# A change to a kernel

A Trainium2 kernel in Tile for eight cores. Each change is traced through the code before it is run; then its result is given, and at the end why.

## The inputs

From the reference program:

~~~python
kernel_name = 'mk_flamingo_gated_d1_seqx_r4_95759a'
_drawn_inputs = setup_float32
def setup_float32(seed: int=0):
    np.random.seed(seed)
    _w = jnp.asarray
    def _rec_inputs():
        import jax
        import jax.numpy as jnp
        _rk = jax.random.key(0)
        x = 7.22e-05 + 1 * jax.random.normal(jax.random.fold_in(_rk, 1), (16, 128, 512), jnp.float32)
        _lenS = 128 - jax.random.randint(jax.random.fold_in(_rk, 7), (16,), 0, max(1, 128 // 4) + 1, jnp.int32)
        _lenS2 = 128 - jax.random.randint(jax.random.fold_in(_rk, 8), (16,), 0, max(1, 128 // 4) + 1, jnp.int32)
        _ctx_2048P = jax.random.normal(jax.random.fold_in(_rk, 11), (16, 16, 512), jnp.float32)
        _ctx_2048c = jax.random.dirichlet(jax.random.fold_in(_rk, 511), 0.3 * jnp.ones((16,), jnp.float32), (16, 128))
        _ctx_2048t = jnp.einsum('bsk,bkd->bsd', _ctx_2048c, _ctx_2048P)
        _ctx_2048t = _ctx_2048t * jax.lax.rsqrt(jnp.mean(jnp.square(_ctx_2048t)) + 1e-12) * 0.953939
        ctx_2048 = 4.13588e-05 + 0.999923 * (_ctx_2048t + 0.3 * jax.random.normal(jax.random.fold_in(_rk, 611), (16, 128, 512), jnp.float32))
        _g = jax.random.normal(jax.random.fold_in(_rk, 9001), (2, 1), jnp.float32)
        _g = jnp.sign(_g) * jnp.maximum(jnp.abs(_g), 1.0) + (_g == 0) * 1.0
        g_xattn = _g[0]
        g_ffn = _g[1]
        return (x, ctx_2048, g_xattn, g_ffn)
    x, ctx_2048, g_xattn, g_ffn = _rec_inputs()
    def _L0_xattn_setup():
        import jax, jax.numpy as jnp
        import numpy as np
        N_HEAD = 8
        key = jax.random.key(0)
        k1, k2, k3 = jax.random.split(key, 3)
        b, d, m = (4, 256, 512)
        c, n = (256, 512)
        q = jax.random.normal(k1, (b, d, m), dtype=jnp.float32)
        k = jax.random.normal(k2, (d // d * b, d, n), dtype=jnp.float32).reshape(b, d, n)
        v = jax.random.normal(k3, (b, c, n), dtype=jnp.float32)
        return {'q': q, 'k': k, 'v': v}
    _L0_xattn_all = _L0_xattn_setup()
    _L0_xattn_in = {k: v for k, v in _L0_xattn_all.items() if k in ()}
    del _L0_xattn_all
    def _L0_ffn_setup():
        import jax, jax.numpy as jnp
        import numpy as np
        B, S, H, E = (4, 512, 512, 8)
        key = jax.random.key(0)
        k_x, k_wg, k_w, k_b = jax.random.split(key, 4)
        x = jax.random.normal(k_x, (B, S, H), dtype=jnp.float32)
        wg = jax.random.normal(k_wg, (H, E), dtype=jnp.float32) * (1.0 / np.sqrt(H))
        W = jax.random.normal(k_w, (E, H, H), dtype=jnp.float32) * (1.0 / np.sqrt(H))
        b = jax.random.normal(k_b, (E, H), dtype=jnp.float32) * 0.01
        return {'x': x, 'wg': wg, 'W': W, 'b': b}
    _L0_ffn_all = _L0_ffn_setup()
    _L0_ffn_in = {k: v for k, v in _L0_ffn_all.items() if k in ('wg', 'W', 'b')}
    del _L0_ffn_all
    return {'x': x, 'ctx_2048': ctx_2048, 'g_xattn': g_xattn, 'g_ffn': g_ffn, 'L0_ffn_wg': _L0_ffn_in['wg'], 'L0_ffn_W': _L0_ffn_in['W'], 'L0_ffn_b': _L0_ffn_in['b']}
def setup_float32(seed=0):
    import zlib
    import numpy as np
    out = dict(_drawn_inputs(seed))
    spreads = {}
    factors = {'L0_ffn_b': 8.0}
    for name, (base, spread) in spreads.items():
        noise = np.random.default_rng([zlib.crc32(name.encode()), seed]).standard_normal(out[name].shape)
        drawn = base * np.exp(spread * noise) if base else spread * noise
        out[name] = jnp.asarray(drawn.astype(out[name].dtype))
    for name, factor in factors.items():
        out[name] = (out[name] * factor).astype(out[name].dtype)
    return out
def setup_inputs():
    return {k: jnp.asarray(v).astype(jnp.bfloat16) for k, v in setup_float32(0).items()}
~~~

## The kernel

This version passes the check below.

~~~python
import concourse.bass as bass
from concourse import mybir
from concourse.masks import make_identity
ALU = mybir.AluOpType
ACTF = mybir.ActivationFunctionType
AX = mybir.AxisListType
BF = mybir.dt.bfloat16
F32 = mybir.dt.float32
U32 = mybir.dt.uint32
GROUPS = [list(range(8))]
SHARD = ("core_a", "core_b", "hbm")
def input_shard_spec():
    return {
        "x": (SHARD, None, None),
        "ctx_2048": (SHARD, None, None),
        "L0_ffn_W": (SHARD, None, None),
    }
def kernel(tc, ins, outs):
    nc = tc.nc
    x, ctx = ins["x"], ins["ctx_2048"]
    W, wg, bias = ins["L0_ffn_W"], ins["L0_ffn_wg"], ins["L0_ffn_b"]
    gx, gf = ins["g_xattn"], ins["g_ffn"]
    out = outs[0]
    V, G, S, T = nc.vector, nc.gpsimd, nc.scalar, nc.tensor
    with (
        tc.sbuf_pool(name="const", bufs=1) as cp,
        tc.sbuf_pool(name="work", bufs=2) as wp,
        tc.sbuf_pool(name="probs", bufs=3) as pp,
        tc.psum_pool(name="ps_s", bufs=2) as pss,
        tc.psum_pool(name="ps_a", bufs=1) as psa,
        tc.psum_pool(name="ps_x", bufs=1) as psx,
    ):
        x0 = [cp.tile([128, 512], BF, name=f"x0{b}") for b in range(2)]
        kk = [cp.tile([128, 512], BF, name=f"kk{b}") for b in range(2)]
        wsb = cp.tile([128, 4, 512], BF, name="wsb")
        wgs = cp.tile([128, 4, 8], BF, name="wgs")
        bsb = cp.tile([40, 512], BF, name="bsb")
        th_in = cp.tile([128, 2], BF, name="th_in")
        th = cp.tile([128, 2], F32, name="th")
        nc.sync.dma_start(out=x0[0][:], in_=x[0])
        S.dma_start(out=kk[0][:], in_=ctx[0])
        nc.sync.dma_start(out=wsb[:], in_=W[0].rearrange("(c p) h -> p c h", p=128))
        S.dma_start(out=x0[1][:], in_=x[1])
        S.dma_start(out=kk[1][:], in_=ctx[1])
        nc.sync.dma_start(out=wgs[:], in_=wg.rearrange("(c p) e -> p c e", p=128))
        nc.sync.dma_start(out=bsb[32:40, :], in_=bias[:, :])
        nc.sync.dma_start(out=th_in[:, 0:1], in_=gx[None, :].to_broadcast([128, 1]))
        xT = [cp.tile([128, 4, 128], BF, name=f"xT{b}") for b in range(2)]
        vT = [cp.tile([128, 4, 8, 17], BF, name=f"vT{b}") for b in range(2)]
        qh = [[cp.tile([128, 512], BF, name=f"qh{b}{h}") for h in range(8)] for b in range(2)]
        dummy = cp.tile([128, 1], F32, name="dummy")
        wm = cp.tile([128, 512], BF, name="wm")
        hidx = cp.tile([128, 8], mybir.dt.int32, name="hidx")
        hshr = cp.tile([128, 8], mybir.dt.int32, name="hshr")
        hmask = cp.tile([128, 8], F32, name="hmask")
        nhalf = cp.tile([128, 1], F32, name="nhalf")
        ident = cp.tile([128, 128], BF, name="ident")
        avg = cp.tile([128, 128], BF, name="avg")
        iota8 = cp.tile([128, 8], F32, name="iota8")
        def consts():
            V.memset(dummy[:], 0.0)
            S.activation(dummy[:], dummy[:], ACTF.Exp)
            V.memset(wm[:], 0.0)
            G.iota(hidx[:], pattern=[[-16, 8]], base=0, channel_multiplier=1)
            G.memset(nhalf[:], -0.5)
            make_identity(nc, ident[:])
            for b in range(2):
                V.memset(vT[b][:, :, :, 16:17], 1.0)
            V.memset(avg[:], 1.0 / 512)
            V.tensor_scalar(hshr[:], hidx[:], 4, None, ALU.arith_shift_right)
            V.tensor_scalar(hmask[:], hshr[:], 0, None, ALU.is_equal)
        def consts2():
            G.iota(
                iota8[:], pattern=[[1, 8]], base=0, channel_multiplier=0, allow_small_or_imprecise_dtypes=True
            )
            G.dma_start(out=th_in[:, 1:2], in_=gf[None, :].to_broadcast([128, 1]))
        def rstd_of(dst, var_ap, n):
            ve = wp.tile([128, 1], F32, name="ve")
            V.tensor_scalar(ve[:n], var_ap, 1e-5, None, ALU.add)
            G.tensor_tensor(dst, ve[:n], nhalf[:n], ALU.pow)
        stat = {}
        def prep(b):
            st = wp.tile([128, 6], F32, name="bnst")
            V.bn_stats(st[:], x0[b][:])
            ag = cp.tile([128, 2], F32, name=f"bnag{b}")
            V.bn_aggr(ag[:], st[:])
            rs = wp.tile([128, 1], F32, name="rs")
            rstd_of(rs[:], ag[:, 1:2], 128)
            rm = cp.tile([128, 8], F32, name=f"rm{b}")
            V.tensor_scalar(rm[:], hmask[:], rs[:], None, ALU.mult)
            stat[b] = (ag, rm)
        def prep_q(b, h):
            ag, rm = stat[b]
            V.tensor_scalar(qh[b][h][:], x0[b][:], ag[:, 0:1], rm[:, h : h + 1], ALU.subtract, ALU.mult)
        def tr_v(b):
            tv = psx.tile([128, 4, 128], BF, name="xx")
            for c in range(4):
                T.transpose(tv[:, c], kk[b][:, c * 128 : (c + 1) * 128], ident[:])
            V.tensor_copy(vT[b][:, :, :, 0:16], tv[:].rearrange("p c (h r) -> p c h r", h=8))
        def tr_x(b):
            tx = psx.tile([128, 4, 128], BF, name="xx")
            for c in range(4):
                T.transpose(tx[:, c], x0[b][:, c * 128 : (c + 1) * 128], ident[:])
            V.tensor_copy(xT[b][:], tx[:])
        wT = cp.tile([128, 4, 512], BF, name="wT")
        wall = cp.tile([128, 8, 2048], BF, name="wall")
        def w_tr(c):
            tw = psx.tile([128, 512], BF, name="xx")
            for o in range(4):
                T.transpose(tw[:, o * 128 : (o + 1) * 128], wsb[:, o, c * 128 : (c + 1) * 128], ident[:])
            V.tensor_copy(wT[:, c], tw[:])
        def w_gather():
            with tc.collective(replica_groups=GROUPS, shared_outs=[wall[:]], sems=1) as cc:
                inc = cc.remote_dma_broadcast_einops(
                    wall[:], wT[:].rearrange("p c o -> p (c o)"), remote_sem=cc.sems[0], repeat="R p f -> S p R f"
                )
                cc.wait_inc(cc.sems[0], inc, acquire=[wall[:]])
        items = [(g, j, c) for g in range(4) for j in range(4) for c in range(4)]
        units, i = [], 0
        while i < 64:
            units.append(items[i : i + 3])
            i += 3
        acc = {}
        def qk_exp(u):
            its = units[u]
            n = 3
            sp = pss.tile([128, n, 512], F32, name="s")
            for k, (g, j, c) in enumerate(its):
                b, h = g // 2, g % 2 * 4 + j
                T.matmul(
                    sp[:, k], lhsT=kk[b][:, c * 128 : (c + 1) * 128], rhs=qh[b][h][:], start=True, stop=True,
                )
            pr = pp.tile([128, n, 512], BF, name="p")
            S.activation(pr[:, : len(its)], sp[:, : len(its)], ACTF.Exp, scale=0.25)
            return pr
        def pv(pr, k, g, j, c):
            b, h = g // 2, g % 2 * 4 + j
            if c == 0 and j == 0:
                acc[g] = psa.tile([128, 4, 4, 17], F32, name="acc")
            for mc in range(4):
                T.matmul(
                    acc[g][:, mc, j], lhsT=pr[:, k, mc * 128 : (mc + 1) * 128], rhs=vT[b][:, c, h],
                    start=(c == 0 and j == 0 and mc == 0), stop=(c == 3 and j == 3 and mc == 3),
                    skip_group_check=True,
                )
        def act_tiles(nm, dt):
            return [cp.tile([128, 4, 128], dt, name=f"{nm}{b}") for b in range(2)]
        x1T, x1b = act_tiles("x1T", F32), act_tiles("x1b", BF)
        xh, xl, sq = act_tiles("xh", BF), act_tiles("xl", BF), act_tiles("sq", BF)
        def part(t, p):
            return t[:, :, 64 * p : 64 * p + 64].rearrange("p a (j r) -> p a j r", j=4)
        def post_attn(g):
            b, p = g // 2, g % 2
            a = acc[g]
            rec = wp.tile([128, 4, 4], F32, name="rec")
            V.reciprocal(rec[:], a[:, :, :, 16])
            at = wp.tile([128, 4, 4, 16], F32, name="at")
            V.scalar_tensor_tensor(
                at[:].rearrange("p a j r -> p (a j) r"), a[:, :, :, 0:16].rearrange("p a j r -> p (a j) r"),
                th[:, 0:1], rec[:].rearrange("p a j -> p (a j)").unsqueeze(2).to_broadcast([128, 16, 16]),
                ALU.mult, ALU.mult,
            )
            V.tensor_tensor(part(x1T[b], p), at[:], part(xT[b], p), ALU.add)
            V.tensor_copy(part(x1b[b], p), part(x1T[b], p))
        def center(g):
            b, p = g // 2, g % 2
            m = psx.tile([128, 4, 16], F32, name="xx")
            for mc in range(4):
                T.matmul(m[:], lhsT=avg[:], rhs=part(x1b[b], p)[:, mc], start=mc == 0, stop=mc == 3)
            xc = wp.tile([128, 4, 4, 16], F32, name="xc")
            V.tensor_tensor(xc[:], part(x1T[b], p), m[:].unsqueeze(1).to_broadcast([128, 4, 4, 16]), ALU.subtract)
            V.tensor_copy(part(xh[b], p), xc[:])
            V.tensor_tensor(part(xl[b], p), xc[:], part(xh[b], p), ALU.subtract)
            V.tensor_tensor(part(sq[b], p), part(xh[b], p), part(xh[b], p), ALU.mult)
        def ffn(b):
            n = 128
            tail = b == 1
            center(2 * b + 1)
            yield 120, 1900 + 300 * tail, False
            lg = psx.tile([n, 9], F32, name="xx")
            for mc in range(4):
                T.matmul(lg[:, 8:9], lhsT=sq[b][:, mc], rhs=avg[:, 0:1], start=mc == 0, stop=False, skip_group_check=True)
                T.matmul(lg[:, 0:8], lhsT=xh[b][:, mc], rhs=wgs[:, mc], start=False, stop=False, skip_group_check=True)
            for mc in range(4):
                T.matmul(lg[:, 0:8], lhsT=xl[b][:, mc], rhs=wgs[:, mc], start=False, stop=mc == 3, skip_group_check=True)
            rs = wp.tile([n, 1], F32, name="rs2")
            rstd_of(rs[:], lg[:, 8:9], n)
            ls = wp.tile([n, 8], F32, name="ls")
            V.tensor_copy(ls[:], lg[:, 0:8])
            mx = wp.tile([n, 8], F32, name="mx")
            V.max(mx[:], ls[:])
            nm = wp.tile([n, 1], F32, name="nm")
            V.tensor_scalar(nm[:], mx[:, 0:1], rs[:], -1.0, ALU.mult, ALU.mult)
            mi = wp.tile([n, 8], U32, name="mi")
            V.max_index(mi[:], mx[:], ls[:])
            mif = wp.tile([n, 1], F32, name="mif")
            V.tensor_copy(mif[:], mi[:, 0:1])
            oh = wp.tile([n, 8], F32, name="oh")
            V.tensor_scalar(oh[:], iota8[:n], mif[:], th[:n, 1:2], ALU.is_equal, ALU.mult)
            yield 220, 1300, ACTS
            ex = wp.tile([n, 8], F32, name="ex")
            sm = wp.tile([n, 1], F32, name="sm")
            S.activation(ex[:], ls[:], ACTF.Exp, bias=nm[:], scale=rs[:], accum_out=sm[:])
            rc = wp.tile([n, 1], F32, name="rc")
            V.reciprocal(rc[:], sm[:])
            cc = wp.tile([n, 40], BF, name="cc")
            V.memset(cc[:, 8:32], 0.0)
            V.tensor_scalar(cc[:, 0:8], oh[:], rc[:], rs[:], ALU.mult, ALU.mult)
            V.tensor_scalar(cc[:, 32:40], oh[:], rc[:], None, ALU.mult)
            yield 0, 1500, False
            xm = wp.tile([128, 8, 4, n], BF, name="xm")
            def masks(h):
                mp = psx.tile([128, 4, n], F32, name="xx")
                for e in range(4):
                    T.matmul(
                        mp[:, e], lhsT=cc[:, h * 4 + e : h * 4 + e + 1].to_broadcast([n, 128]), rhs=ident[:],
                        start=True, stop=True,
                    )
                ms = wp.tile([128, 4, n], BF, name="ms")
                if tail:
                    S.copy(ms[:], mp[:])
                else:
                    V.tensor_copy(ms[:], mp[:])
                for e in range(4):
                    V.tensor_tensor(
                        xm[:, h * 4 + e], xh[b][:], ms[:, e].unsqueeze(1).to_broadcast([128, 4, n]), ALU.mult
                    )
            masks(0)
            yield 300, 1100 + 900 * (1 - tail), False
            masks(1)
            yield 300, (300 if tail else 1e6), True
            ov = out.rearrange("(r b) t f -> b t r f", b=2)[b]
            free = pss.tile([128, 3, 512], F32, name="s")
            os = [free[:, 0, 0:256], free[:, 1, 0:256]]
            for k, o in enumerate(os):
                lo, f = 256 * k, 256
                for mc in range(2):
                    T.matmul(
                        o[:, mc * 128 : mc * 128 + 128], lhsT=x1b[b][:, 2 * k + mc], rhs=ident[:],
                        start=mc == 0, stop=False, skip_group_check=True,
                    )
                yield 130, 0, True
                for e in range(8):
                    if k == 0 and e == 5:
                        ct = psx.tile([40, n], BF, name="xx")
                        T.transpose(ct[:], cc[:], ident[:n, :n])
                        cs = wp.tile([40, n], BF, name="cs")
                        V.tensor_copy(cs[:], ct[:])
                    for mc in range(4):
                        T.matmul(
                            o[:, 0:f], lhsT=xm[:, e, mc], rhs=wall[:, e, mc * 512 + lo : mc * 512 + lo + f],
                            start=False, stop=False, skip_group_check=True,
                        )
                        if mc % 2:
                            yield 300, 0, True
                T.matmul(
                    o[:, 0:f], lhsT=cs[32:40], rhs=bsb[32:40, lo : lo + f], start=False, stop=True,
                    skip_group_check=True,
                )
                y = cp.tile([128, f], BF, name=f"y{b}{k}")
                if tail:
                    S.copy(y[:, 0:128], o[:, 0:128])
                    V.tensor_copy(y[:, 128:f], o[:, 128:f])
                else:
                    V.tensor_copy(y[:], o[:, 0:f])
                ev = cp.tile([128, 8, f], BF, name=f"ev{b}{k}")
                with tc.collective(replica_groups=GROUPS, shared_outs=[ev[:]], sems=1) as cc2:
                    inc = cc2.remote_dma_broadcast_einops(
                        ev[:], y[:], remote_sem=cc2.sems[0], repeat="R p f -> S p R f"
                    )
                    cc2.wait_inc(cc2.sems[0], inc, acquire=[ev[:]])
                nc.sync.dma_start(out=ov[:, :, lo : lo + f], in_=ev[:])
                yield 250, 0, True
            yield 0, 0, True
        ACTS = "acts"
        class Task:
            def __init__(self, gen, ready, bulk=False):
                self.gen, self.ready, self.bulk = gen, ready, bulk
        def once(fn, cost):
            fn()
            yield cost, 0, False
        back = []
        def step_back(t, bulk_ok, act_ok=True):
            for task in sorted(back, key=lambda q: q.bulk is True):
                if task.ready > t or (task.bulk is True and not bulk_ok) or (task.bulk is ACTS and not act_ok):
                    continue
                try:
                    cost, delay, task.bulk = next(task.gen)
                except StopIteration:
                    back.remove(task)
                    return 0.0
                task.ready = t + cost + delay
                return cost
            return None
        PE, ACT, DVE, POOL = (
            mybir.EngineType.PE, mybir.EngineType.Activation, mybir.EngineType.DVE, mybir.EngineType.Pool,
        )
        nu = len(units)
        prs, pend, exp_end = {}, [], {}
        state = {"pe": 0.0, "hold": 0.0}
        def add(fn, cost, ready):
            back.append(Task(once(fn, cost), ready, True))
        def qk_step(u):
            prs[u] = qk_exp(u)
            state["pe"] += 266 * len(units[u])
            exp_end[u] = max(exp_end.get(u - 1, 0.0), state["pe"] + 200) + len(units[u]) * 427 + 50
        def pv_step():
            while pend:
                pr, k, it = pend[0]
                if it[1] == 0 and it[2] == 0 and state["pe"] < state["hold"]:
                    break
                pend.pop(0)
                pv(pr, k, *it)
                state["pe"] += 100
                if it[1] == 3 and it[2] == 3:
                    g = it[0]
                    post_attn(g)
                    state["hold"] = state["pe"] + 800
                    if g % 2 == 0:
                        back.append(Task(once(lambda: center(g), 150), state["pe"] + (1800 if g == 0 else 6000)))
                    else:
                        back.append(Task(ffn(g // 2), state["pe"] + (1700 if g == 1 else 2400)))
        def settle():
            while back:
                for task in back:
                    task.ready = 0.0
                state["pe"] += step_back(state["pe"], True)
        def fill(until, least):
            n = 0
            while True:
                c = step_back(state["pe"], state["pe"] + 100 < until or n < least)
                if c is None:
                    if state["pe"] + 100 >= until:
                        break
                    state["pe"] += 50
                else:
                    n += c > 0
                    state["pe"] += c
        done_q = set()
        def need_q(u):
            for g, j, c in units[u] if u < nu else []:
                if (g // 2, g % 2 * 4 + j) not in done_q:
                    done_q.add((g // 2, g % 2 * 4 + j))
                    prep_q(g // 2, g % 2 * 4 + j)
        def heat(n):
            warm = psx.tile([128, 512], F32, name="xx")
            for _ in range(n):
                T.matmul(warm[:], lhsT=wm[:, 0:128], rhs=wm[:], start=True, stop=True)
        def unit_step(u):
            if u > 0:
                bulk = False
                fill(exp_end.get(u - 1, exp_end[min(u - 1, nu - 1)]), 1 if bulk else 0)
                state["pe"] = max(state["pe"], exp_end[u - 1] + 150 if u <= nu else 0)
            need_q(u + 3)
            if u + 1 < nu:
                qk_step(u + 1)
            state["pe"] += step_back(state["pe"], False, False) or 0.0
            if u == 4:
                S.activation(th[:], th_in[:], ACTF.Tanh)
            if 1 <= u <= nu:
                pend.extend((prs[u - 1], k, it) for k, it in enumerate(units[u - 1]))
            pv_step()
        def w_chain():
            for c in range(4):
                w_tr(c)
                yield 430, 700, True
            w_gather()
            yield 0, 0, True
        with tc.manual_schedule(engines={PE, ACT, DVE, POOL}):
            consts()
            heat(6)
            prep(0)
            need_q(0)
            tr_v(0)
            heat(4)
            qk_step(0)
            need_q(1)
            need_q(2)
            unit_step(0)
            consts2()
            back.append(Task(w_chain(), 0, True))
            add(lambda: tr_x(0), 300, 4500)
            for u in range(1, 6):
                unit_step(u)
                if u == 2:
                    prep(1)
            settle()
        with tc.manual_schedule(engines={PE, ACT}):
            add(lambda: tr_v(1), 300, 8000)
            add(lambda: tr_x(1), 300, 10000)
            for u in range(6, nu + 1):
                unit_step(u)
            while pend:
                state["pe"] = max(state["pe"], state["hold"])
                pv_step()
            for task in back:
                task.ready = min(task.ready, state["pe"] + 3000)
                if task.bulk is True:
                    task.ready = 0.0
            while back:
                c = step_back(state["pe"], True)
                state["pe"] += 50 if c is None else c
~~~

## The check

Each version is built for the chip and then run in the instruction-level simulator with its race detector on. The run must end, and the outputs must be finite and agree with the reference within bounds. A version can fail by a data race, a semaphore race, a deadlock, NaN or inf, wrong values, a read of memory that it has not written, or a refusal by the build. The simulator fills memory that was never written with NaN and refuses most reads of bytes that still belong to an earlier tile. Tile gives a tile its slot at its first write; tiles of one tag take their slots in the order in which the code first writes them, while other ready work may be reordered; a deadlock over slots is found when the kernel is built. The race detector takes semaphore waits and drains, with what follows from them, as order. Queue order serves between TensorE's matmuls and transposes, except in the row-tile case below; on another engine it does not order a compute instruction's write after an earlier compute instruction's read, whatever the distance. It also counts as data races, when nothing orders them, two engines on one PSUM bank and 32-partition quadrant, reads included; two matmuls from different row tiles of one tiling mode into one bank and quadrant; and two Pool instructions in which different Q7 cores both read or both write the same 16 partitions, the cores being counted from each operand's start partition. A wait on an engine's compute instruction covers its earlier compute instructions. Most reads of SBUF or PSUM bytes last written under another tensor's name are refused, padding included.

## Change 1, to the kernel above

~~~diff
--- before.py
+++ after.py
@@ -176,7 +176,7 @@
             n = 128
             tail = b == 1
             center(2 * b + 1)
-            yield 120, 1900 + 300 * tail, False
+            yield 120, 1900 + 600 * tail, False
             lg = psx.tile([n, 9], F32, name="xx")
             for mc in range(4):
                 T.matmul(lg[:, 8:9], lhsT=sq[b][:, mc], rhs=avg[:, 0:1], start=mc == 0, stop=False, skip_group_check=True)
@@ -197,7 +197,7 @@
             V.tensor_copy(mif[:], mi[:, 0:1])
             oh = wp.tile([n, 8], F32, name="oh")
             V.tensor_scalar(oh[:], iota8[:n], mif[:], th[:n, 1:2], ALU.is_equal, ALU.mult)
-            yield 220, 1300, ACTS
+            yield 220, 1300 + 300 * tail, ACTS
             ex = wp.tile([n, 8], F32, name="ex")
             sm = wp.tile([n, 1], F32, name="sm")
             S.activation(ex[:], ls[:], ACTF.Exp, bias=nm[:], scale=rs[:], accum_out=sm[:])
@@ -207,7 +207,7 @@
             V.memset(cc[:, 8:32], 0.0)
             V.tensor_scalar(cc[:, 0:8], oh[:], rc[:], rs[:], ALU.mult, ALU.mult)
             V.tensor_scalar(cc[:, 32:40], oh[:], rc[:], None, ALU.mult)
-            yield 0, 1500, False
+            yield 0, 1500 + 200 * tail, False
             xm = wp.tile([128, 8, 4, n], BF, name="xm")
             def masks(h):
                 mp = psx.tile([128, 4, n], F32, name="xx")
@@ -319,12 +319,7 @@
                     if g % 2 == 0:
                         back.append(Task(once(lambda: center(g), 150), state["pe"] + (1800 if g == 0 else 6000)))
                     else:
-                        back.append(Task(ffn(g // 2), state["pe"] + (1700 if g == 1 else 2400)))
-        def settle():
-            while back:
-                for task in back:
-                    task.ready = 0.0
-                state["pe"] += step_back(state["pe"], True)
+                        back.append(Task(ffn(g // 2), state["pe"] + (1700 if g == 1 else 4000)))
         def fill(until, least):
             n = 0
             while True:
@@ -343,9 +338,9 @@
                     done_q.add((g // 2, g % 2 * 4 + j))
                     prep_q(g // 2, g % 2 * 4 + j)
         def heat(n):
-            warm = psx.tile([128, 512], F32, name="xx")
+            warm = pss.tile([128, 3, 512], F32, name="s")
             for _ in range(n):
-                T.matmul(warm[:], lhsT=wm[:, 0:128], rhs=wm[:], start=True, stop=True)
+                T.matmul(warm[:, 0], lhsT=wm[:, 0:128], rhs=wm[:], start=True, stop=True)
         def unit_step(u):
             if u > 0:
                 bulk = False
@@ -384,7 +379,6 @@
                 unit_step(u)
                 if u == 2:
                     prep(1)
-            settle()
         with tc.manual_schedule(engines={PE, ACT}):
             add(lambda: tr_v(1), 300, 8000)
             add(lambda: tr_x(1), 300, 10000)
@@ -394,7 +388,6 @@
                 state["pe"] = max(state["pe"], state["hold"])
                 pv_step()
             for task in back:
-                task.ready = min(task.ready, state["pe"] + 3000)
                 if task.bulk is True:
                     task.ready = 0.0
             while back:
~~~

### Trace

1. Hunks in order.
 - First yield of `ffn`: the tail delay goes from 1900+300 to 1900+600. Python time only.
 - Second yield: 300 more for the tail, still `ACTS`.
 - Third yield: 200 more for the tail.
 - `pv_step`: the ready offset for `ffn(1)` goes from 2400 to 4000, and `settle` is deleted.
 - `heat`: the tile moves from pool `psx`, tag "xx" (one bank), to pool `pss`, tag "s", shape [128, 3, 512] F32 (three banks). The matmul writes `warm[:, 0]`.
 - The call `settle()` after `unit_step(5)` is deleted.
 - The final loop no longer caps `task.ready` at `state["pe"] + 3000`.

2. The three yield delays and the 4000. Each only changes a task's `ready`, hence where in the program pieces of `ffn(1)` are written. The pieces stay in order inside their generator. Could one be lost? The final `while back:` adds 50 to `state["pe"]` on None, so every ready time is reached in the end. These close.

3. The dropped cap. `yield 300, (300 if tail else 1e6), True` is the only huge delay, and it marks a bulk task. If `ffn(0)` already stands there, `task.ready = 0.0` releases it. If it arrives later, the loop takes about 20000 passes of 50, which is slow Python but finite.

4. `heat`. PSUM: `pss` has 2 bufs of 3 banks = 6, `acc` is 4·4·17·4 = 1088 bytes = 1 bank, and "xx" is 1 bank: 8 in all, the same tags as before. `heat(6)` takes the first "s" slot, `heat(4)` the second, and `qk_exp(0)` reuses the first. The heat tiles are written by TensorE and read by nobody, so reuse is TensorE after TensorE, which the check's queue order serves. `warm[:, 0]` is 512 fp32 = 2 KiB, one bank, as the Trainium skill's PSUM page demands of a matmul. `wm` is written by `V.memset(wm[:], 0.0)` in `consts()`. Does a later reader see unwritten banks? `S.activation(pr[:, : len(its)], sp[:, : len(its)], ...)` reads only banks that unit's matmuls wrote. Nothing found here.

5. The removal of `settle()`. It forced every entry of `back` to be written before `unit_step(6)`. Entries at that point: `w_chain` (ready 0, bulk) and `tr_x(0)` (ready 4500, bulk). `tr_x(0)` holds the only write of `xT[0]`: `V.tensor_copy(xT[b][:], tx[:])`. The reader is `post_attn(0)`: `V.tensor_tensor(part(x1T[b], p), at[:], part(xT[b], p), ALU.add)`. Question: is `tr_x(0)` written ahead of `post_attn(0)` without `settle`? The clock must be run by hand.

6. The units have three items each. Group 0 is items 0 to 15; item 15, (0,3,3), is the first of `units[5]`. `pend.extend` uses `units[u - 1]`, so it arrives in `unit_step(6)`. A bulk task runs only where `step_back` has `bulk_ok`. In `fill` that is `state["pe"] + 100 < until or n < least`, with `least` 0 because `bulk = False`. The other call is `step_back(state["pe"], False, False)`, never bulk.

7. First trips.
 - `qk_step(0)`: pe 798, exp_end[0] = 998+1281+50 = 2329.
 - `unit_step(0)`: `qk_step(1)` makes pe 1596, exp_end[1] = 2329+1331 = 3660.
 - `unit_step(1)`: `fill(2329)` at pe 1596 allows bulk. `w_chain` writes `w_tr(0)`, ready 1596+430+700 = 2726, pe 2026. `tr_x(0)` needs 4500, `w_chain` 2726; pe climbs by 50 to 2276, where 2376 ≥ 2329 ends it. pe = 2329+150 = 2479; `qk_step(2)` gives 3277, exp_end[2] 4991; three `pv` give 3577.

8. Middle trips.
 - `unit_step(2)`: `fill(3660)`, 3677 is not below 3660, so no bulk. pe 3810, then 4608, exp_end[3] 6322, after pv 4908.
 - `unit_step(3)`: `fill(4991)`, 5008 is not below. pe 5141, 5939, exp_end[4] 7653, after pv 6239.
 - `unit_step(4)`: `fill(6322)`, 6339 is not below. pe 6472, 7270, exp_end[5] 8984, after pv 7570.
 - `unit_step(5)`: `fill(7653)`, 7670 is not below. pe 7803, 8601, exp_end[6] 10315, after pv 8901.

 By the end of the first `manual_schedule`, `tr_x(0)` has not run.

9. The second block appends `tr_v(1)` and `tr_x(1)`. `unit_step(6)`: `fill(8984)` at pe 8901 tests 9001 < 8984, false, and `0 < 0`, false, so bulk tasks are skipped again and the loop breaks. pe becomes 9134, and `qk_step(7)` makes it 9932. The next `step_back` has bulk off. Then item (0,3,3) is popped: `it[1] == 3 and it[2] == 3` calls `post_attn(0)`. Its add reads `part(xT[0], 0)` with no write of `xT[0]` yet in the program; `tr_x(0)` is written later. No dependency can point from this read to a write that comes after it.

10. Does some other line write `xT[0]`? It is allocated with `cp.tile` and only `tr_x` copies into it; `prep`, `tr_v` and `consts` do not touch it. So the read finds a tile with no data. How the builder handles a read ahead of a tile's first write is not in the printed lines; it might also stop there. Tile's slot being taken at the first write makes that a possible alternative.

11. Remaining places. `w_chain` also moves into the second block, ahead of `tr_v(1)` among bulk tasks. `wall` is still gathered by a chain whose reader is `ffn(0)`, itself held as bulk behind the earlier entry `w_chain`. `tr_v(1)` is wanted only in `unit_step(11)`; any fault there would come later than `post_attn(0)`.

12. Weighing. The `heat` move and the delays close. The removal of `settle()` leaves the write of `xT[0]` after its first reader on a fixed, build-time order, so the fault does not depend on scheduling. Forecast: a read of never-written memory, `xT[0]` in `post_attn(0)`. Less likely forms of the same fault are a refusal or a deadlock at build, or NaN carried onward.

Verdict before the run: it reads memory that it has not written, or goes out of bounds (chance of passing: 4 in 100).

### Result

The version read memory that it had not written, or went out of bounds.

~~~text
concourse.bass_interp.WorkerFailure: Worker process crashed during simulation: 1 (exit code 1), 2 (exit code 1), 3 (exit code 1), 4 (exit code 1), 5 (exit code 1), 6 (exit code 1), 7 (exit code 1), 8 (exit code 1)
Worker 1 raised RuntimeError: Attempt to read data for sbuf tensor xT0_129 (id: 15) accessed memory that's uninitialized
(The other workers' errors are in this exception's `raised`, and on stderr.)
~~~

## Trying a fix

Step 9 found it: `xT0` in the message is `xT[0]`, read by `post_attn(0)` in `unit_step(6)` before `tr_x(0)` is written; the deleted `settle()` call set it off. Moving `tr_x(0)` alone would leave `w_chain` ahead of `tr_v(1)`, starved past `unit_step(11)`. Draining `back` cures both.

~~~diff
--- before.py
+++ after.py
@@ -321,4 +321,9 @@
                     else:
                         back.append(Task(ffn(g // 2), state["pe"] + (1700 if g == 1 else 4000)))
+        def settle():
+            while back:
+                for task in back:
+                    task.ready = 0.0
+                state["pe"] += step_back(state["pe"], True)
         def fill(until, least):
             n = 0
@@ -380,4 +385,5 @@
                 if u == 2:
                     prep(1)
+            settle()
         with tc.manual_schedule(engines={PE, ACT}):
             add(lambda: tr_v(1), 300, 8000)
~~~

The drain writes `xT[0]` and the gather before `unit_step(6)`. Its cost also raises `state["pe"]`, so bulk work fits in `unit_step(8)` and `tr_v(1)` comes before its readers, as in the passing version. The `heat` tiles, later `ffn(1)` delays and missing cap stay. PSUM remains 6+1+1 banks. The remaining risk is the changed order of `ffn(0)` and `ffn(1)` pieces at the end; each holds one of the two "s" slots, so this looks small. Chance of passing: 93 in 100.

The patched version passed the check.

The run confirms that the restored drain puts the writers ahead of their readers in the simulator; the patched version was not run on a chip. It cures the fault, not just the check. It gives up one part of the change, the removal of `settle()`, and with it the freedom to emit the rest of `w_chain` among later units. `tr_v(1)`, another place at risk, now falls in `unit_step(8)`. No run tested the `heat` move, the delays or the dropped cap alone.

## Why change 1 failed

The deciding rule is not in the printed lines but in how Tile tracks accesses: dependencies follow program order, so a read gets no edge to a write that comes after it. Before the change, `settle()` emptied `back` ahead of `unit_step(6)`, whatever the modelled clock said. A chip would be harmed too: stale SBUF bytes would enter `x1T[0]` and the output (not run).

The trace in hindsight. The forecast was right, by the real cause; steps 7 to 9 decided it, and the clock recounts exactly.

False: step 6, "The other call is `step_back(state["pe"], False, False)`": a third call, in the last loop, passes `True`. Step 6, "The units have three items each": 64 items make 21 units of three and one of one. Step 11, "`w_chain` also moves into the second block": `w_tr(0)` stays in `unit_step(1)`; only the rest moves. Step 11, "held as bulk behind the earlier entry `w_chain`": a task with `task.ready > t` is skipped, so a ready `ffn(0)` may pass it.

The result settles step 10's doubt: the build accepted the read. Also false: step 5, "`w_chain` (ready 0, bulk)": before `unit_step(6)` its ready time is the 2726 of step 7. Step 5, "The reader is `post_attn(0)`": `post_attn(1)` reads `xT[0]` too. Step 11, "wanted only in `unit_step(11)`": there `post_attn(1)` sets `hold`, which stops item (2,0,0), so `vT[1]` is first read in `unit_step(12)` at the earliest. Step 11 left `tr_v(1)` open; by the clock of the patched version it is written in `unit_step(8)`, before that read.

To carry over. When a forced drain of a queue of deferred emitters is removed, run the clock that admits them, and check that each buffer's writer is emitted before its first reader.
